# A change to a kernel

A Trainium2 kernel in raw Bass. Each change is traced through the code before it is run; then its result is given, and at the end why.

## The inputs

From the reference program:

~~~python
kernel_name = 'mk_sandwich_d1_jaxref_r8_7b3f67'
_drawn_inputs = setup_inputs
def setup_inputs(seed: int=0):
    np.random.seed(seed)
    _w = jnp.asarray
    def _L0_attn_setup():
        import jax, jax.numpy as jnp
        import numpy as np
        B, S, D, H, HD = (2, 256, 128, 16, 64)
        key = jax.random.key(seed)
        ks = jax.random.split(key, 5)
        sc = 1.0 / np.sqrt(D)
        return {'x': jax.random.normal(ks[0], (B, S, D), jnp.float32), 'Wq': jax.random.normal(ks[1], (D, H, HD), jnp.float32) * sc, 'bq': jnp.zeros((H, HD), jnp.float32), 'Wk': jax.random.normal(ks[2], (D, H, HD), jnp.float32) * sc, 'bk': jnp.zeros((H, HD), jnp.float32), 'Wv': jax.random.normal(ks[3], (D, H, HD), jnp.float32) * sc, 'bv': jnp.zeros((H, HD), jnp.float32), 'Wo': jax.random.normal(ks[4], (H, HD, D), jnp.float32) * (1.0 / np.sqrt(H * HD)), 'bo': jnp.zeros((D,), jnp.float32)}
    _L0_attn_in = _L0_attn_setup()
    def _L0_ffn_setup():
        import jax, jax.numpy as jnp
        import numpy as np
        D_MODEL, D_FF, RANK = (128, 512, 32)
        B, S = (4, 512)
        key = jax.random.key(seed)
        ks = jax.random.split(key, 7)
        return {'x': jax.random.normal(ks[0], (B, S, D_MODEL), dtype=jnp.float32), 'U1': jax.random.normal(ks[1], (D_MODEL, RANK), dtype=jnp.float32) * 0.02, 'V1': jax.random.normal(ks[2], (RANK, D_FF), dtype=jnp.float32) * 0.02, 'b1': jnp.zeros((D_FF,), dtype=jnp.float32), 'U2': jax.random.normal(ks[3], (D_FF, RANK), dtype=jnp.float32) * 0.02, 'V2': jax.random.normal(ks[4], (RANK, D_MODEL), dtype=jnp.float32) * 0.02, 'b2': jnp.zeros((D_MODEL,), dtype=jnp.float32)}
    _L0_ffn_in = _L0_ffn_setup()
    _d = {'L0_attn_x': _L0_attn_in['x'], 'L0_attn_Wq': _L0_attn_in['Wq'], 'L0_attn_bq': _L0_attn_in['bq'], 'L0_attn_Wk': _L0_attn_in['Wk'], 'L0_attn_bk': _L0_attn_in['bk'], 'L0_attn_Wv': _L0_attn_in['Wv'], 'L0_attn_bv': _L0_attn_in['bv'], 'L0_attn_Wo': _L0_attn_in['Wo'], 'L0_attn_bo': _L0_attn_in['bo'], 'L0_ffn_U1': _L0_ffn_in['U1'], 'L0_ffn_V1': _L0_ffn_in['V1'], 'L0_ffn_b1': _L0_ffn_in['b1'], 'L0_ffn_U2': _L0_ffn_in['U2'], 'L0_ffn_V2': _L0_ffn_in['V2'], 'L0_ffn_b2': _L0_ffn_in['b2']}
    _x0 = _d['L0_attn_x']
    _d['L0_attn_x'] = jax.random.normal(jax.random.fold_in(jax.random.key(seed), 1), (2, 2048, 128), dtype=_x0.dtype)
    del _x0
    return _d
def setup_inputs(seed=0):
    import zlib
    import numpy as np
    out = dict(_drawn_inputs(seed))
    spreads = {'L0_attn_bq': (0.0, 0.269),
     'L0_attn_bk': (0.0, 0.8),
     'L0_attn_bv': (0.0, 0.1),
     'L0_attn_bo': (0.0, 0.1),
     'L0_ffn_b1': (0.0, 0.408),
     'L0_ffn_b2': (0.0, 0.1)}
    factors = {'L0_ffn_U1': 8.0, 'L0_ffn_V1': 8.0, 'L0_ffn_U2': 3.36, 'L0_ffn_V2': 2.795}
    for name, (base, spread) in spreads.items():
        noise = np.random.default_rng([zlib.crc32(name.encode()), seed]).standard_normal(out[name].shape)
        drawn = base * np.exp(spread * noise) if base else spread * noise
        out[name] = jnp.asarray(drawn.astype(out[name].dtype))
    for name, factor in factors.items():
        out[name] = (out[name] * factor).astype(out[name].dtype)
    return out
~~~

## The kernel

This version passes the check below. Parts that the changes do not touch are left out, as marked.

~~~python
import concourse.bass as bass
from concourse import mybir
from contextlib import ExitStack
F32 = mybir.dt.float32
F32R = mybir.dt.float32r
ALU = mybir.AluOpType
ACT = mybir.ActivationFunctionType
AX = mybir.AxisListType
P = 128
B, S, D = 2, 2048, 128
H, HD = 16, 64
FF, RANK = 512, 32
EPS = 1e-5
PAIRS = H // 2
T = S // P
CH = 512
NC = S // CH
TC = CH // P
SCALE = float(HD) ** -0.5
UNITS = PAIRS * B
# ... lines 21 to 24 left out
RING = 8
Q_RING = 4
SHARE, GROUP = 192, 4
LEAD = 22
ADDS = T - 1
K_AT = {(0, 0): 0, (0, 6): 1, (1, 0): 2, (1, 6): 3}
V_AT = {(2, 0): 0, (2, 6): 1, (3, 0): 2, (3, 6): 3}
MERGE_AT, L_AT, DENOM_OUT_AT, RECIP_AT, NEG_MAX_AT, NORM_AT = 1, 2, 3, 5, 4, 7
# ... lines 33 to 38 stand in the diff
FFN_PE = dict(xT=7, p=9, h0=11, h1=12, h2=13, h3=14, q=16, z=18)
LOW, NORM3, OUT = 5, 9, 10
# ... lines 41 to 46 stand in the diff
    if d == LATE_WO_AT and G == CHUNKS - 1:
        return G - 1
    return None
def ffn_pe(n, half):
    return [(stage, g) for g in range(NG) for stage, at in FFN_PE.items() if 2 * FFN_BASE[g] + at == 2 * n + half]
def ffn_at(n, offset):
    return [g for g in range(NG) if FFN_BASE[g] + offset == n]
def spare_banks():
    out = {}
    def use(*key):
        out[key] = f"r{len(out) % 3}"
# ... lines 58 to 67 stand in the diff
                use("M", G + 1)
            if projected_at(G, d) is not None:
                use("Wo", projected_at(G, d))
        for stage, g in ffn_pe(n, 0):
            use(stage, g)
# ... lines 73 to 85 left out
SPARE = spare_banks()
def build(nc, x, Wq, bq, Wk, bk, Wv, bv, Wo, bo, U1, V1, b1, U2, V2, b2, out):
    x_v = x.rearrange("b (t p) d -> p (b t) d", p=P)
# ... lines 89 to 97 left out
    with ctx:
        def sb(name, shape, dt=F32):
            return ctx.enter_context(nc.sbuf_tensor(name, shape, dt))
        ident = sb("ident", [P, P])
        ones = sb("ones", [P, HD])
        m_all = sb("m_all", [P, 2, 2, CH])
        xnT = sb("xnT", [P, B * S])
        y_acc = sb("y_acc", [P, B * T, D])
        w_qkv = sb("w_qkv", [P, 2, 3, P])
        b_qk = sb("b_qk", [P, 2, 2])
        b_v = sb("b_v", [P, 2, P])
        w_o = sb("w_o", [P, 2, D])
        k_hi = sb("k_hi", [P, 2, S], F32R)
        k_lo = sb("k_lo", [P, 2, S], F32R)
        q_hi = sb("q_hi", [P, Q_RING, CH], F32R)
        q_lo = sb("q_lo", [P, Q_RING, CH], F32R)
        v_sb = sb("v_sb", [P, 2, T, P])
        probs = sb("probs", [P, RING, 2, CH])
        total = sb("total", [P, 2, 2, CH])
        denom = sb("denom", [P, 2, CH])
        denom_4 = sb("denom_4", [P, CH // 2])
        denom_col = sb("denom_col", [P, CH // HD])
        o_sb = sb("o_sb", [P, 2, CH])
        max_part = sb("max_part", [P, 2, 2, TC, NC])
# ... lines 122 to 133 stand in the diff
        u1 = sb("u1", [P, SPLIT])
        b1c = sb("b1c", [P, FF // P])
        u2 = sb("u2", [P, FF // P, RANK])
        v2 = sb("v2", [P, D])
        b2r = sb("b2r", [P, D])
        xn = sb("xn", [P, 2, TC, D])
        xnT2 = sb("xnT2", [P, 2, CH])
        q_parts = sb("q_parts", [P, 2, CH])
        z_sb = sb("z_sb", [P, 2, TC, D])
# ... lines 143 to 146 left out
        score_ps = [psum(f"score_ps{n}", [P, 2, CH]) for n in range(2)]
        spare_ps = psum("spare_ps", [P, 3, CH])
        o_ps = psum("o_ps", [P, CH])
# ... lines 150 to 163 stand in the diff
        f_names = """v1_high v1_split f_low f_ep1 f_ep2 f_ep3 ffn_w_in g_in0 g_in1 f_st1 f_mv1 f_rs1 f_yn f_x1 f_st2 f_mv2 f_rs2 f_xn f_xT_ps f_xT f_p_ps f_p
            f_h_ps f_h f_q_ps f_q f_z_ps f_z f_st3 f_mv3 f_rs3 f_zn f_out out_dma0 out_dma1""".split()
# ... lines 166 to 168 left out
        FFN_W_N = 16 * (3 + 3 + 1 + 1 + FF // P + 1)
        v1_third = v1_split[2 * RANK:SPLIT, :]
# ... lines 171 to 187 stand in the diff
                self.user = {}
            def take(self, name, kind, n):
                pe = self.pe
# ... lines 191 to 200 stand in the diff
                    pe.wait_ge(s["m_evac"], k + 1)
                elif was == "L":
                    pe.wait_ge(s["denom_copied"], k + 1)
                elif was == "Wo":
                    pe.wait_ge(s["y_done"], k + 1)
                elif was == "max":
                    pe.wait_ge(s["max_done"], k + 1)
                elif was == "o":
                    pe.wait_ge(s["o_copied"], k + 1)
                elif was in ("h0", "h1", "h2", "h3"):
                    pe.wait_ge(f["f_h"], k * (FF // P) + int(was[1]) + 1)
                elif was is not None:
                    pe.wait_ge(f[{"xT": "f_xT", "p": "f_low", "q": "f_q", "z": "f_z"}[was]], k + 1)
                self.user[name] = (kind, n)
                return bank[name]
            def project_k(self, u, c, name=None):
                pe, b, slot = self.pe, u % B, u // B % 2
# ... lines 218 to 227 stand in the diff
                last.then_inc(s["k_ps"], 1)
            def project_q(self, G, name=None):
                u, c = G // NC, G % NC
                b, slot = u % B, u // B % 2
                ps = self.take(name or SPARE["Q", G], "Q", G)
                cols = slice(b * S + c * CH, b * S + (c + 1) * CH)
                for h in range(2):
                    last = nc.tensor.matmul(ps[half(h), :], w_qkv[:, slot, 0, half(h)], xnT[:, cols], start=True, stop=True)
                last.then_inc(s["q_ps"], 1)
            def project_v(self, u, c, name=None):
                b, slot = u % B, u // B % 2
                ps = self.take(name or SPARE["V", u * NC + c], "V", u * NC + c)
                for t in range(TC):
                    for k in range(2):
                        at0 = b * S + c * CH + t * P + k * HD
                        last = nc.tensor.matmul(ps[half(k), t * P:(t + 1) * P], xnT[:, at0:at0 + HD],
                                                w_qkv[:, slot, 2, :], start=True, stop=True)
# ... lines 245 to 256 stand in the diff
                                            k_hi[half(h), b, kc * CH:(kc + 1) * CH], start=True, stop=True)
                last.then_inc(s["max_ready"], 1)
            def transpose_max(self, G, name=None):
# ... lines 260 to 278 stand in the diff
                    nc.tensor.matmul(score_ps[j][:, h, :], k_hi[half(h), b, keys], q_hi[half(h), G % Q_RING, :],
                                     start=False, stop=False, skip_group_check=True)
                for h in range(2):
                    nc.tensor.matmul(score_ps[j][:, h, :], k_hi[half(h), b, keys], q_lo[half(h), G % Q_RING, :],
                                     start=False, stop=False, skip_group_check=True)
                for h in range(2):
                    last = nc.tensor.matmul(score_ps[j][:, h, :], k_lo[half(h), b, keys], q_hi[half(h), G % Q_RING, :],
                                            start=False, stop=True, skip_group_check=True)
                last.then_inc(s["score_ready"], 1)
            def values(self, st):
                pe = self.pe
# ... lines 290 to 296 stand in the diff
                    last = nc.tensor.matmul(o_ps[half(h), :], v_sb[:, b, kt, half(h)], probs[:, st % RING, h, :],
                                            start=(kt == 0), stop=(kt == T - 1))
                last.then_inc(s["pv_done"], 1)
            def denominators(self, G):
                self.pe.wait_ge(s["sum_done"], (G + 1) * ADDS)
                self.pe.wait_ge(s["merge_done"], G + 1)
                ps = self.take(SPARE["L", G], "L", G)
                for h in range(2):
                    for k in range(2):
                        at = (2 * h + k) * 32
                        last = nc.tensor.matmul(ps[at:at + 32, 0:CH // 2], ones[:, 0:32],
                                                total[:, G % 2, h, k * (CH // 2):(k + 1) * (CH // 2)], start=True, stop=True)
                last.then_inc(s["denom_ps_ready"], 1)
            def last_denominators(self, G):
# ... lines 311 to 313 left out
                for h in range(2):
                    last = nc.tensor.matmul(ps[half(h), :], ones[:], total[:, G % 2, h, :], start=True, stop=True)
                last.then_inc(s["denom_ps_ready"], 1)
            def out_projection(self, G):
                self.pe.wait_ge(s["o_norm_done"], G + 1)
                ps = self.take(SPARE["Wo", G], "Wo", G)
                for t in range(TC):
                    for k in range(2):
                        at0 = t * P + k * HD
                        last = nc.tensor.matmul(ps[half(k), t * D:(t + 1) * D], o_sb[:, G % 2, at0:at0 + HD],
# ... lines 324 to 333 stand in the diff
                for stage, g in ffn_pe(n, half_step):
                    j, name = g % 2, SPARE[stage, g]
                    if stage == "xT":
                        pe.wait_ge(f["f_xn"], TC * (g + 1))
                        ps = self.take(name, "xT", g)
                        for t in range(TC):
                            last = nc.tensor.transpose(ps[:, t * P:(t + 1) * P], xn[:, j, t, :], ident[:])
                        last.then_inc(f["f_xT_ps"], 1)
# ... lines 342 to 355 left out
                    elif stage == "q":
                        ps = self.take(name, "q", g)
                        for k in range(FF // P):
                            pe.wait_ge(f["f_h"], g * (FF // P) + k + 1)
                            last = nc.tensor.matmul(ps[k * RANK:(k + 1) * RANK, :], u2[:, k, :], hT[:, k, :],
                                                    start=True, stop=True)
                        last.then_inc(f["f_q_ps"], 1)
                    else:
                        pe.wait_ge(f["f_q"], g + 1)
                        ps = self.take(name, "z", g)
                        for t in range(TC):
                            last = nc.tensor.matmul(ps[:, t * D:(t + 1) * D], q_parts[:, j, t * P:(t + 1) * P], v2[:],
                                                    start=True, stop=True)
                        last.then_inc(f["f_z_ps"], 1)
# ... lines 370 to 398 stand in the diff
                    me.transpose_max(G + 1)
                if projected_at(G, d) is not None:
                    me.out_projection(projected_at(G, d))
                me.ffn(n, 0)
# ... lines 403 to 424 left out
        def act_k(act, u, c, name=None):
            n = u * NC + c
            ps = bank[name or SPARE["K", n]]
            act.wait_ge(s["k_ps"], n + 1)
            if u >= 2 and c == 0:
                act.wait_ge(s["score_ready"], (u - 1) * NC * T)
                act.wait_ge(s["max_ready"], (u - 1) * NC * T)
            nc.scalar.activation(k_hi[:, u % B, c * CH:(c + 1) * CH], ps, ACT.Identity,
                                 bias=b_qk[:, u // B % 2, 1:2]).then_inc(s["k_hi_done"], 1)
        def act_q(act, G, name=None):
            ps = bank[name or SPARE["Q", G]]
            act.wait_ge(s["q_ps"], G + 1)
            if G >= Q_RING:
                act.wait_ge(s["score_ready"], (G - Q_RING + 1) * T)
            nc.scalar.activation(q_hi[:, G % Q_RING, :], ps, ACT.Identity,
                                 bias=b_qk[:, G // (B * NC) % 2, 0:1]).then_inc(s["q_hi_done"], 1)
        def act_m(act, G, name=None):
            act.wait_ge(s["m_ps"], G + 1)
            if G >= 2:
                act.wait_ge(s["m_out"], 16 * (G - 1))
# ... lines 445 to 452 stand in the diff
                act.wait_ge(m_dma[G % 2], 16 * (G // 2 + 1))
            nc.scalar.activation(score_ps[st % 2][:], m_all[:, G % 2], ACT.Copy).then_inc(s["seed_done"], 1)
        def act_exp(act, st):
            act.wait_ge(s["score_ready"], st + 1)
            if st >= RING:
                was = st - RING
                G, kt = was // T, was % T
                act.wait_ge(s["pv_done"], was + 1)
# ... lines 461 to 473 left out
        def act_ffn(act, n, half_step):
            for stage, g in ffn_pe(n, half_step):
# ... lines 476 to 489 left out
                elif stage in ("h0", "h1", "h2", "h3"):
# ... lines 491 to 494 left out
                    if g == 0 and k == 0:
                        act.wait_ge(s["pv_done"], (UNITS - 1) * NC * T)
                    nc.scalar.activation(hT[:, k, :], ps, ACT.Gelu_apprx_tanh, bias=b1c[:, k:k + 1]).then_inc(f["f_h"], 1)
                elif stage == "q":
                    act.wait_ge(f["f_q_ps"], g + 1)
# ... lines 500 to 527 stand in the diff
                    act_m(act, G + 1)
                act_ffn(act, n, 0)
                act_exp(act, 2 * n)
                act_exp(act, 2 * n + 1)
# ... lines 532 to 537 stand in the diff
                if d == L_AT and G:
# ... lines 539 to 542 left out
        def statistics(dve, tiles, slot, stats_sem, mv_sem, n):
            for t in range(TC):
                ins = nc.vector.bn_stats(ln_stats[:, slot, t, :], tiles[t])
            ins.then_inc(stats_sem, 1)
            dve.wait_ge(stats_sem, n + 1)
            for t in range(TC):
                ins = nc.vector.bn_aggr(ln_mv[:, slot, t, :], ln_stats[:, slot, t, :])
            ins.then_inc(mv_sem, 1)
        def normalise(dve, tiles, outs, slot, mv_sem, rstd_sem, out_sem, n):
            dve.wait_ge(mv_sem, n + 1)
            dve.wait_ge(rstd_sem, n + 1)
# ... lines 554 to 572 stand in the diff
            if u >= 2 and c == 0:
                dve.wait_ge(s["pv_done"], (u - 1) * NC * T)
# ... lines 575 to 581 stand in the diff
            nc.vector.reduce_max(max_part[:, G % 2, h, qt, kc:kc + 1], bank[max_bank(n, h)], AX.X).then_inc(s["max_done"], 1)
        def dve_neg_max(dve, G):
            dve.wait_ge(s["max_done"], 2 * T * (G + 1))
            if G == 0:
                dve.wait_ge(s["const_ready"], 3)
            if G >= 2:
                dve.wait_ge(s["m_ps"], G - 1)
            nc.vector.tensor_reduce(neg_max[:, G % 2, 0:2 * TC], max_part[:, G % 2].rearrange("p h q k -> p (h q) k"), AX.X, ALU.max,
                                    negate=True).then_inc(s["neg_max_done"], 1)
        def dve_k(dve, u, c, name=None):
            n = u * NC + c
            ps = bank[name or SPARE["K", n]]
            dve.wait_ge(s["k_hi_done"], n + 1)
            cols = slice(c * CH, (c + 1) * CH)
            nc.vector.scalar_tensor_tensor(k_lo[:, u % B, cols], ps, b_qk[:, u // B % 2, 1:2],
                                           k_hi[:, u % B, cols].bitcast(F32), ALU.add, ALU.subtract).then_inc(s["k_split"], 1)
        def dve_q(dve, G, name=None):
            ps = bank[name or SPARE["Q", G]]
            dve.wait_ge(s["q_hi_done"], G + 1)
            nc.vector.scalar_tensor_tensor(q_lo[:, G % Q_RING, :], ps, b_qk[:, G // (B * NC) % 2, 0:1],
                                           q_hi[:, G % Q_RING, :].bitcast(F32), ALU.add, ALU.subtract).then_inc(s["q_split"], 1)
# ... lines 603 to 609 left out
        def dve_merge(dve, G):
# ... lines 611 to 613 left out
            nc.vector.tensor_reduce(total[:, G % 2, 0, 0:SHARE], part_sum[:].rearrange("p g n -> p n g"),
                                    AX.X, ALU.add).then_inc(s["merge_done"], 1)
# ... lines 616 to 618 left out
        def norm(eng, G):
            eng.wait_ge(s["denom_dma"], 32 * (G + 1))
            eng.wait_ge(s["o_copied"], G + 1)
# ... lines 622 to 632 stand in the diff
        def dve_z(dve, n):
            for g in ffn_at(n, NORM3):
# ... lines 635 to 638 left out
                nc.vector.tensor_tensor(z_sb[:, j], bank[SPARE["z", g]].rearrange("p (t d) -> p t d", t=TC),
                                        b2r[:].unsqueeze(1).to_broadcast([P, TC, D]), ALU.add).then_inc(f["f_z"], 1)
# ... lines 641 to 667 left out
        def dve_low(dve, n):
            for g in ffn_at(n, LOW):
                j = g % 2
                if g == 0:
                    dve.wait_ge(f["v1_high"], 1)
                    nc.vector.tensor_tensor(v1_third, v1_f32[2 * RANK:SPLIT], v1_third.bitcast(F32),
                                            ALU.subtract).then_inc(f["v1_split"], 2)
                dve.wait_ge(f["f_p"], g + 1)
# ... lines 676 to 714 stand in the diff
                    dve_max(dve, 2 * n + LEAD, 1)
# ... lines 716 to 762 left out
            nc.gpsimd.tensor_tensor(others(total[:, G % 2]), so_far, others(probs[:, st % RING]), ALU.add).then_inc(s["sum_done"], 1)
        def inverse_deviation(pool, slot, mv_ready, added, rstd_ready, n):
            pool.wait_ge(mv_ready, n + 1)
            nc.gpsimd.tensor_scalar(ln_var[:, slot, :], ln_mv[:, slot, :, 1], EPS, None, ALU.add).then_inc(added, 1)
            pool.wait_ge(added, n + 1)
            nc.gpsimd.tensor_tensor(ln_rstd[:, slot, :], ln_var[:, slot, :], minus_half[:], ALU.pow).then_inc(rstd_ready, 1)
# ... lines 769 to 775 left out
        def pool_program(pool):
            nc.gpsimd.memset(minus_half[:], -0.5).then_inc(s["half_ready"], 1)
            pool.wait_ge(s["half_ready"], 1)
            nc.gpsimd.memset(ident[:], 0.0).then_inc(s["ident_ready"], 1)
            pool.wait_ge(s["ident_ready"], 1)
            nc.gpsimd.affine_select(out=ident[:], in_=ident[:], compare_op=ALU.not_equal, fill=1.0, base=0,
                                    pattern=[[-1, P]], channel_multiplier=1).then_inc(s["const_ready"], 1)
# ... lines 783 to 793 stand in the diff
                    pool_add(pool, st)
# ... lines 795 to 813 stand in the diff
                sp.wait_ge(s["seed_done"], (G - 1) * T)
            sp.dma_start(m_dram[G % 2], max_rows[:, G % 2, :]).then_inc(s["m_out"], 16)
            sp.wait_ge(s["m_out"], 16 * (G + 1))
            sp.dma_start(m_all[:, G % 2].rearrange("p h n -> p (h n)"),
                         m_dram[G % 2].rearrange("r n -> (r n)").partition_broadcast(P)).then_inc(m_dma[G % 2], 16)
# ... lines 819 to 829 left out
        def sp_ffn_weights(sp):
# ... lines 831 to 838 left out
            sp.dma_start(b2r[:], b2.partition_broadcast(P)).then_inc(f["ffn_w_in"], 16)
        def sp_ffn(sp, n):
            for g in ffn_at(n, OUT):
# ... lines 842 to 867 stand in the diff
                    sp_denom_out(sp, G - 1)
# ... lines 869 to 910 left out
~~~

## The check

Each version is built for the chip and then run in the instruction-level simulator with its race detector on. The run must end, and the outputs must be finite and agree with the reference within bounds. A version can fail by a data race, a semaphore race, a deadlock, NaN or inf, wrong values, a read of memory that it has not written, or a refusal by the build. The simulator fills memory that was never written with NaN and refuses most reads of bytes that still belong to an earlier tile.

## Change 1, to the kernel above

~~~diff
--- before.py
+++ after.py
@@ -33,6 +33,11 @@
 Q_AT, M_AT = 4, 5
 WO_AT, LATE_NORM_AT, LATE_WO_AT = 1, 6, 7
 WEIGHTS_AT = 2
+FIRST_K_AT = {(1, 0): 0, (1, 5): 1, (1, 7): 2, (2, 5): 3}
+FIRST_V_AT = {(2, 7): 0, (3, 0): 1, (3, 3): 2, (3, 5): 3}
+OWN_V_AT = {(0, 0): 1, (0, 1): 2, (0, 2): 3}
+LATE_X_AT = {7: 4, 9: 5, 11: 6, 19: 7}
+LATE_STATISTICS, LATE_RSTD, LATE_NORMALISE = 4, 3, 2
 NG = B * NC
 FFN_BASE = [488, 492, 496, 500, 504, 508, 512, 515]
 NORM1, X1, NORM2 = 0, 1, 2
@@ -41,6 +46,14 @@
 END_L, END_WO, END_Y = DOUBLES + 1, DOUBLES + 2, DOUBLES + 2
 LAST = FFN_BASE[-1] + OUT + 1
 SPLIT = 3 * RANK
+def keys_at(u, c, d):
+    at = K_AT if u else FIRST_K_AT
+    return (u + 1, at[c, d]) if (c, d) in at and u + 1 < UNITS else None
+def values_at(u, c, d):
+    if u == 0 and (c, d) in OWN_V_AT:
+        return 0, OWN_V_AT[c, d]
+    at = V_AT if u else FIRST_V_AT
+    return (u + 1, at[c, d]) if (c, d) in at and u + 1 < UNITS else None
 def projected_at(G, d):
     if d == WO_AT and G >= 2:
         return G - 2
@@ -58,10 +71,14 @@
     for n in range(LAST):
         G, u, c, d = n // PER_CHUNK, n // (PER_CHUNK * NC), n // PER_CHUNK % NC, n % PER_CHUNK
         if n < DOUBLES:
-            if (c, d) in K_AT and u + 1 < UNITS:
-                use("K", (u + 1) * NC + K_AT[c, d])
-            if (c, d) in V_AT and u + 1 < UNITS:
-                use("V", (u + 1) * NC + V_AT[c, d])
+            if n in LATE_X_AT:
+                use("xnT", LATE_X_AT[n])
+            if keys_at(u, c, d):
+                v, k = keys_at(u, c, d)
+                use("K", v * NC + k)
+            if values_at(u, c, d):
+                v, k = values_at(u, c, d)
+                use("V", v * NC + k)
             if d == Q_AT and G + 2 < CHUNKS:
                 use("Q", G + 2)
             if d == M_AT and G + 1 < CHUNKS:
@@ -122,12 +139,14 @@
         neg_max = sb("neg_max", [P, 2, HD])
         max_rows = sb("max_rows", [2 * TC, 2, P])
         part_sum = sb("part_sum", [P, T // GROUP, SHARE])
-        ln_stats = sb("ln_stats", [P, 3, TC, 6])
-        ln_mv = sb("ln_mv", [P, 3, TC, 2])
-        ln_rstd = sb("ln_rstd", [P, 3, TC])
-        ln_var = sb("ln_var", [P, 3, TC])
+        ln_stats = sb("ln_stats", [P, 4, TC, 6])
+        ln_mv = sb("ln_mv", [P, 4, TC, 2])
+        ln_rstd = sb("ln_rstd", [P, 4, TC])
+        ln_shift = sb("ln_shift", [P, 4, TC])
+        ln_var = sb("ln_var", [P, 4, TC])
         minus_half = sb("minus_half", [P, TC])
         xg = sb("xg", [P, 2, TC, D])
+        bo_sb = sb("bo_sb", [P, D])
         v1_split = sb("v1_split", [SPLIT, FF], F32R)
         p_split = sb("p_split", [SPLIT, 2, CH], F32R)
         v1_f32 = sb("v1_f32", [SPLIT, FF])
@@ -150,14 +169,14 @@
         bank = {"s00": score_ps[0][:, 0, :], "s01": score_ps[0][:, 1, :], "s10": score_ps[1][:, 0, :],
                 "s11": score_ps[1][:, 1, :], "r0": spare_ps[:, 0, :], "r1": spare_ps[:, 1, :], "r2": spare_ps[:, 2, :],
                 "o": o_ps[:]}
-        names = """half_ready ident_ready const_ready x_in0 x_in1 x_late0 x_late1 eps_added stats_done mv_done rstd_done xn_done
-            xnT_ps_ready xnT_done y_init w_in0 w_in1 k_ps q_ps v_ps m_ps k_hi_done q_hi_done k_split q_split v_done
-            m_evac m_out m_dma0 m_dma1 banks_open seed_done score_ready exp_done pv_done sum_done part_done merge_done denom_ps_ready
+        names = """half_ready ident_ready const_ready x_in0 x_in1 x_in2 x_in3 x_in4 x_in5 x_in6 x_in7 bo_in
+            eps_added minus_mean stats_done mv_done rstd_done xn_done
+            xnT_ps_ready xnT_done first_copied first_split w_in0 w_in1 k_ps q_ps v_ps m_ps k_hi_done q_hi_done k_split q_split v_done
+            m_evac m_out m_dma0 m_dma1 seed_done score_ready exp_done pv_done sum_done part_done merge_done denom_ps_ready
             denom_copied col_dma recip_done scratch_dma denom_dma o_copied o_norm_done wo_ps_ready y_done max_ready max_done
             neg_max_done""".split()
         s = {n: ctx.enter_context(nc.semaphore(n)) for n in names}
-        x_in = [s["x_in0"], s["x_in1"]]
-        x_late = [s["x_late0"], s["x_late1"]]
+        x_in = [s[f"x_in{g}"] for g in range(NG)]
         w_in = [s["w_in0"], s["w_in1"]]
         m_dma = [s["m_dma0"], s["m_dma1"]]
         W_DMA_N = 7 * 16
@@ -171,17 +190,27 @@
         pT = [p_split[:, j, :] for j in range(2)]
         pT_low = [p_split[RANK:2 * RANK, j, :] for j in range(2)]
         hT = v_sb[:, 0].rearrange("p t n -> p (t n)").rearrange("p (f n) -> p f n", f=FF // P)
-        first_xn = probs[:].rearrange("p r h n -> p r (h n)")[:, :, 0:CH].rearrange("p r (t d) -> p r t d", t=TC)
-        late_x = [first_xn[:, 2 + j] for j in range(2)]
+        first_probs = probs[:].rearrange("p r h n -> p r (h n)")
+        first_xn = first_probs[:, :, 0:CH].rearrange("p r (t d) -> p r t d", t=TC)
+        def normalised_x(g):
+            return first_xn[:, g] if g < NC else xn[:, g % 2]
+        def first_f32(kind, c):
+            return first_probs[:, c, CH:2 * CH] if kind == "K" else z_sb[:, c].rearrange("p t d -> p (t d)")
         def half(h):
             return slice(h * HD, (h + 1) * HD)
-        FIRST_MAX_BANKS = [("r0", "r1"), ("s00", "s01"), ("s10", "s11")]
-        FIRST_XT_BANK = ["s00", "s01"] * 2 + ["o"] * 4
-        FIRST_K_BANK = ["s10", "s11", "r0", "r1"]
-        FIRST_V_BANK = ["s00", "s01", "s10", "s11"]
-        LATE_X_AFTER = {3: 4, 7: 5, 11: 6, 15: 7}
+        FIRST_XT_BANK = ["o", "s10"] * 2
+        FIRST_K_BANK = ["s11", "r2"] * 2
+        FIRST_Q_BANK = ["r2", "s11"]
+        FIRST_V_BANK = "s10"
+        FIRST_MAX_BANKS = [("r0", "r1"), ("s00", "s01")] * (T // 2 + 1) + [("o", "r2"), ("r0", "r1")] * ((LEAD - T) // 2 - 1)
+        FIRST_COPIES = [("K", 0), ("Q", 0), ("K", 1), ("K", 2), ("K", 3), ("Q", 1)]
+        def copied(kind, n):
+            return FIRST_COPIES.index((kind, n)) + 1
         def max_bank(n, h):
-            return FIRST_MAX_BANKS[n % 3][h] if n < LEAD else SPARE["max", 2 * n + h]
+            return FIRST_MAX_BANKS[n][h] if n < LEAD else SPARE["max", 2 * n + h]
+        def max_step(n):
+            qt, kc = n % T // NC, n % NC
+            return (n // T, qt, kc) if n >= T else (0, kc, qt)
         class Pe:
             def __init__(self, pe):
                 self.pe = pe
@@ -191,10 +220,12 @@
                 was, k = self.user.get(name, (None, 0))
                 if was == "xnT":
                     pe.wait_ge(s["xnT_done"], k + 1)
+                elif was == "K" and k < NC or was == "Q" and k < 2:
+                    pe.wait_ge(s["first_copied"], copied(was, k))
                 elif was == "K":
-                    pe.wait_ge(s["k_split"], k + 1)
+                    pe.wait_ge(s["k_split"], k - NC + 1)
                 elif was == "Q":
-                    pe.wait_ge(s["q_split"], k + 1)
+                    pe.wait_ge(s["q_split"], k - 1)
                 elif was == "V":
                     pe.wait_ge(s["v_done"], k + 1)
                 elif was == "M":
@@ -218,10 +249,8 @@
                 ps = self.take(name or SPARE["K", u * NC + c], "K", u * NC + c)
                 if c == 0:
                     pe.wait_ge(w_in[slot], W_DMA_N * (u // B // 2 + 1))
-                if u == 0:
-                    pe.wait_ge(s["xnT_done"], c + 1)
-                elif u == 1 and c == 0:
-                    pe.wait_ge(s["xnT_done"], NG)
+                if u < B:
+                    pe.wait_ge(s["xnT_done"], u * NC + c + 1)
                 cols = slice(b * S + c * CH, b * S + (c + 1) * CH)
                 for h in range(2):
                     last = nc.tensor.matmul(ps[half(h), :], w_qkv[:, slot, 1, half(h)], xnT[:, cols], start=True, stop=True)
@@ -245,12 +274,12 @@
                 last.then_inc(s["v_ps"], 1)
             def max_pair(self, n):
                 pe = self.pe
-                G, u, b = n // T, n // (T * NC), n // (T * NC) % B
-                qt, kc = n % T // NC, n % NC
+                G, qt, kc = max_step(n)
+                u, b = G // NC, G // NC % B
                 ps = [self.take(max_bank(n, h), "max", 2 * n + h) for h in range(2)]
                 if n % T == 0:
                     pe.wait_ge(s["q_hi_done"], G + 1)
-                if n % (T * NC) < NC:
+                if n % (T * NC) < NC or n < T:
                     pe.wait_ge(s["k_hi_done"], u * NC + kc + 1)
                 for h in range(2):
                     last = nc.tensor.matmul(ps[h], q_hi[half(h), G % Q_RING, qt * P:(qt + 1) * P],
@@ -260,19 +289,15 @@
                 ps = self.take(name or SPARE["M", G], "M", G)
                 self.pe.wait_ge(s["neg_max_done"], G + 1)
                 nc.tensor.matmul(ps[0:HD, 0:P], neg_max[:, G % 2, :], ident[:], start=True, stop=True).then_inc(s["m_ps"], 1)
-            def open_banks(self):
-                for j in range(2):
-                    for h in range(2):
-                        ps = self.take(f"s{j}{h}", None, 0)
-                        last = nc.tensor.matmul(ps, k_hi[half(h), 0, 0:P], q_hi[half(h), 0, :], start=True, stop=True)
-                last.then_inc(s["banks_open"], 1)
             def scores(self, st):
                 pe = self.pe
                 G, kt, u, b, j = st // T, st % T, st // (T * NC), st // (T * NC) % B, st % 2
-                if kt == 0:
-                    pe.wait_ge(s["q_split"], G + 1)
-                if st % (T * NC) == 0:
-                    pe.wait_ge(s["k_split"], (u + 1) * NC)
+                if kt == 0 and G >= 2:
+                    pe.wait_ge(s["q_split"], G - 1)
+                elif kt == 0:
+                    pe.wait_ge(s["first_split"], max(copied("K", NC - 1), copied("Q", G)))
+                if st % (T * NC) == 0 and u:
+                    pe.wait_ge(s["k_split"], u * NC)
                 pe.wait_ge(s["seed_done"], st + 1)
                 keys = slice(kt * P, (kt + 1) * P)
                 for h in range(2):
@@ -290,7 +315,9 @@
                 G, kt, u, b = st // T, st % T, st // (T * NC), st // (T * NC) % B
                 if kt == 0:
                     self.take("o", "o", G)
-                if st % (T * NC) == 0:
+                if u == 0 and kt % TC == 0:
+                    pe.wait_ge(s["v_done"], kt // TC + 1)
+                elif st % (T * NC) == 0:
                     pe.wait_ge(s["v_done"], (u + 1) * NC)
                 pe.wait_ge(s["exp_done"], st + 1)
                 for h in range(2):
@@ -324,10 +351,10 @@
                                                 w_o[:, G // (B * NC) % 2, :], start=True, stop=True)
                 last.then_inc(s["wo_ps_ready"], 1)
             def transpose_x(self, g):
-                ps = self.take(FIRST_XT_BANK[g], "xnT", g)
+                ps = self.take(FIRST_XT_BANK[g] if g < NC else SPARE["xnT", g], "xnT", g)
                 self.pe.wait_ge(s["xn_done"], TC * (g + 1))
                 for t in range(TC):
-                    last = nc.tensor.transpose(ps[:, t * P:(t + 1) * P], first_xn[:, g % 2, t, :], ident[:])
+                    last = nc.tensor.transpose(ps[:, t * P:(t + 1) * P], normalised_x(g)[:, t, :], ident[:])
                 last.then_inc(s["xnT_ps_ready"], 1)
             def ffn(self, n, half_step):
                 pe = self.pe
@@ -370,29 +397,38 @@
         def pe_program(pe):
             me = Pe(pe)
             pe.wait_ge(s["const_ready"], 1)
-            for g in range(NC):
-                me.transpose_x(g)
-                if g:
-                    me.project_k(0, g - 1, FIRST_K_BANK[g - 1])
-            me.project_k(0, NC - 1, FIRST_K_BANK[NC - 1])
-            me.project_q(0, "r2")
-            for c in range(NC):
-                me.project_v(0, c, FIRST_V_BANK[c])
-            for n in range(LEAD):
+            me.transpose_x(0)
+            me.project_k(0, 0, FIRST_K_BANK[0])
+            me.project_q(0, FIRST_Q_BANK[0])
+            me.transpose_x(1)
+            me.max_pair(0)
+            me.max_pair(1)
+            me.project_k(0, 1, FIRST_K_BANK[1])
+            me.max_pair(2)
+            me.transpose_x(2)
+            me.max_pair(3)
+            me.max_pair(4)
+            me.project_k(0, 2, FIRST_K_BANK[2])
+            me.max_pair(5)
+            me.transpose_x(3)
+            me.max_pair(6)
+            me.project_k(0, 3, FIRST_K_BANK[3])
+            for n in range(7, LEAD):
                 me.max_pair(n)
-                if n == 2:
-                    me.project_q(1, "r2")
-                if n in LATE_X_AFTER:
-                    me.transpose_x(LATE_X_AFTER[n])
+                if n == 8:
+                    me.project_q(1, FIRST_Q_BANK[1])
+                if n == 10:
+                    me.project_v(0, 0, FIRST_V_BANK)
                 if n == T:
                     me.transpose_max(0, "r2")
-            me.open_banks()
             for n in range(DOUBLES):
                 G, u, c, d = n // PER_CHUNK, n // (PER_CHUNK * NC), n // PER_CHUNK % NC, n % PER_CHUNK
-                if (c, d) in K_AT and u + 1 < UNITS:
-                    me.project_k(u + 1, K_AT[c, d])
-                if (c, d) in V_AT and u + 1 < UNITS:
-                    me.project_v(u + 1, V_AT[c, d])
+                if n in LATE_X_AT:
+                    me.transpose_x(LATE_X_AT[n])
+                if keys_at(u, c, d):
+                    me.project_k(*keys_at(u, c, d))
+                if values_at(u, c, d):
+                    me.project_v(*values_at(u, c, d))
                 if d == Q_AT and G + 2 < CHUNKS:
                     me.project_q(G + 2)
                 if d == M_AT and G + 1 < CHUNKS:
@@ -445,8 +481,10 @@
             nc.scalar.activation(max_rows[:, G % 2, :], bank[name or SPARE["M", G]][0:2 * TC, 0:P], ACT.Copy).then_inc(s["m_evac"], 1)
         def act_seed(act, st):
             G = st // T
-            if st < 2:
-                act.wait_ge(s["banks_open"], 1)
+            if st == 0:
+                act.wait_ge(s["max_done"], 2 * (T + 2))
+            elif st == 1:
+                act.wait_ge(s["v_done"], 1)
             else:
                 act.wait_ge(s["exp_done"], st - 1)
             if st % T < 2:
@@ -500,28 +538,46 @@
                     if g >= 2:
                         act.wait_ge(f["f_z_ps"], g - 1)
                     nc.scalar.activation(q_parts[:, j, :], ps, ACT.Copy).then_inc(f["f_q"], 1)
+        def act_x(act, g):
+            act.wait_ge(s["rstd_done"], g + 1)
+            if g >= NC + 2:
+                act.wait_ge(s["xnT_ps_ready"], g - 1)
+            for t in range(TC):
+                nc.scalar.activation(normalised_x(g)[:, t, :], y_acc[:, g * TC + t, :], ACT.Identity,
+                                     bias=ln_shift[:, g % NC, t:t + 1], scale=ln_rstd[:, g % NC, t:t + 1]).then_inc(s["xn_done"], 1)
+        def act_xnT(act, g):
+            act.wait_ge(s["xnT_ps_ready"], g + 1)
+            ps = bank[FIRST_XT_BANK[g] if g < NC else SPARE["xnT", g]]
+            nc.scalar.activation(xnT[:, g * CH:(g + 1) * CH], ps, ACT.Copy).then_inc(s["xnT_done"], 1)
+        def act_copy(act, kind, c, name):
+            at = 1 if kind == "K" else 0
+            nc.scalar.activation(first_f32(kind, c), bank[name], ACT.Identity, bias=b_qk[:, 0, at:at + 1]).then_inc(s["first_copied"], 1)
         def act_program(act):
-            for g in range(NC):
-                act.wait_ge(s["xnT_ps_ready"], g + 1)
-                nc.scalar.activation(xnT[:, g * CH:(g + 1) * CH], bank[FIRST_XT_BANK[g]], ACT.Copy).then_inc(s["xnT_done"], 1)
-                if g:
-                    act_k(act, 0, g - 1, FIRST_K_BANK[g - 1])
-            act_k(act, 0, NC - 1, FIRST_K_BANK[NC - 1])
-            act_q(act, 0, "r2")
-            act.wait_ge(s["y_init"], 16)
-            nc.scalar.activation(y_acc[:, 1:B * T, :], y_acc[:, 0:1, :].to_broadcast([P, B * T - 1, D]),
-                                 ACT.Copy).then_inc(s["y_init"], 1)
-            act_q(act, 1, "r2")
-            for g in range(NC, NG):
-                act.wait_ge(s["xnT_ps_ready"], g + 1)
-                nc.scalar.activation(xnT[:, g * CH:(g + 1) * CH], bank[FIRST_XT_BANK[g]], ACT.Copy).then_inc(s["xnT_done"], 1)
+            weights(act, 0)
+            act_x(act, 0)
+            act_x(act, 1)
+            act_xnT(act, 0)
+            act_k(act, 0, 0, FIRST_K_BANK[0])
+            act_copy(act, "K", 0, FIRST_K_BANK[0])
+            act_q(act, 0, FIRST_Q_BANK[0])
+            act_copy(act, "Q", 0, FIRST_Q_BANK[0])
+            for c in range(1, NC):
+                act_xnT(act, c)
+                if c + 1 < NC:
+                    act_x(act, c + 1)
+                act_k(act, 0, c, FIRST_K_BANK[c])
+                act_copy(act, "K", c, FIRST_K_BANK[c])
+            act_q(act, 1, FIRST_Q_BANK[1])
+            act_copy(act, "Q", 1, FIRST_Q_BANK[1])
             act_m(act, 0, "r2")
             act_seed(act, 0)
             act_seed(act, 1)
             for n in range(DOUBLES):
                 G, u, c, d = n // PER_CHUNK, n // (PER_CHUNK * NC), n // PER_CHUNK % NC, n % PER_CHUNK
-                if (c, d) in K_AT and u + 1 < UNITS:
-                    act_k(act, u + 1, K_AT[c, d])
+                if n in LATE_X_AT:
+                    act_xnT(act, LATE_X_AT[n])
+                if keys_at(u, c, d):
+                    act_k(act, *keys_at(u, c, d))
                 if d == Q_AT and G + 2 < CHUNKS:
                     act_q(act, G + 2)
                 if d == M_AT and G + 1 < CHUNKS:
@@ -532,6 +588,8 @@
                 if n + 1 < DOUBLES:
                     act_seed(act, 2 * n + 2)
                     act_seed(act, 2 * n + 3)
+                if n + LATE_NORMALISE in LATE_X_AT:
+                    act_x(act, LATE_X_AT[n + LATE_NORMALISE])
                 act_ffn(act, n, 1)
                 if d == 0 and G:
                     act_o(act, G - 1)
@@ -554,19 +612,11 @@
             for t in range(TC):
                 nc.vector.tensor_scalar(outs[t], tiles[t], ln_mv[:, slot, t, 0:1], ln_rstd[:, slot, t:t + 1],
                                         ALU.subtract, ALU.mult).then_inc(out_sem, 1)
-        def x_tiles(g):
-            return [(xg[:, g % 2] if g < NG - 2 else late_x[g % 2])[:, t, :] for t in range(TC)]
         def dve_x_statistics(dve, g):
-            if g < NG - 2:
-                dve.wait_ge(x_in[g % 2], 16 * (g // 2 + 1))
-            else:
-                dve.wait_ge(x_late[g % 2], 16)
-            statistics(dve, x_tiles(g), g % 2, s["stats_done"], s["mv_done"], g)
-        def dve_x_normalise(dve, g):
-            if g >= 2:
-                dve.wait_ge(s["xnT_ps_ready"], g - 1)
-            normalise(dve, x_tiles(g), [first_xn[:, g % 2, t, :] for t in range(TC)], g % 2,
-                      s["mv_done"], s["rstd_done"], s["xn_done"], g)
+            dve.wait_ge(x_in[g], 16)
+            if g >= NC:
+                dve.wait_ge(s["xn_done"], TC * (g - NC + 1))
+            statistics(dve, [y_acc[:, g * TC + t, :] for t in range(TC)], g % NC, s["stats_done"], s["mv_done"], g)
         def dve_v(dve, u, c, name=None):
             ps = bank[name or SPARE["V", u * NC + c]]
             dve.wait_ge(s["v_ps"], u * NC + c + 1)
@@ -575,7 +625,7 @@
             nc.vector.tensor_tensor(v_sb[:, u % B, c * TC:(c + 1) * TC, :], ps.rearrange("p (t n) -> p t n", t=TC),
                                     b_v[:, u // B % 2, :].unsqueeze(1).to_broadcast([P, TC, P]), ALU.add).then_inc(s["v_done"], 1)
         def dve_max(dve, n, h):
-            G, qt, kc = n // T, n % T // NC, n % NC
+            G, qt, kc = max_step(n)
             dve.wait_ge(s["max_ready"], n + 1)
             if n % T == 0 and h == 0 and G >= 2:
                 dve.wait_ge(s["neg_max_done"], G - 1)
@@ -622,11 +672,14 @@
             eng.tensor_tensor(o_sb[:, G % 2], o_sb[:, G % 2], denom[:, G % 2], ALU.mult).then_inc(s["o_norm_done"], 1)
         def dve_y(dve, G):
             dve.wait_ge(s["wo_ps_ready"], G + 1)
-            if G == 0:
-                dve.wait_ge(s["y_init"], 17)
             g = G // NC % B * NC + G % NC
             part = y_acc[:, g * TC:(g + 1) * TC, :]
-            nc.vector.tensor_tensor(part, bank[SPARE["Wo", G]].rearrange("p (t n) -> p t n", t=TC), part, ALU.add).then_inc(s["y_done"], 1)
+            so_far = part
+            if G < B * NC:
+                dve.wait_ge(s["bo_in"], 16)
+                dve.wait_ge(s["xn_done"], TC * (g + 1))
+                so_far = bo_sb[:].unsqueeze(1).to_broadcast([P, TC, D])
+            nc.vector.tensor_tensor(part, bank[SPARE["Wo", G]].rearrange("p (t n) -> p t n", t=TC), so_far, ALU.add).then_inc(s["y_done"], 1)
         def tiles(g):
             x1 = y_acc[:, g * TC:(g + 1) * TC, :]
             return x1, [x1[:, t, :] for t in range(TC)], [z_sb[:, g % 2, t, :] for t in range(TC)]
@@ -676,39 +729,29 @@
                 nc.vector.tensor_tensor(pT_low[j], bank[SPARE["p", g]][RANK:2 * RANK, :], pT_low[j].bitcast(F32),
                                         ALU.subtract).then_inc(f["f_low"], 1)
         def dve_program(dve):
-            dve_x_statistics(dve, 0)
-            for g in range(1, NC):
+            for g in range(NC):
                 dve_x_statistics(dve, g)
-                dve_x_normalise(dve, g - 1)
-            dve_x_normalise(dve, NC - 1)
-            for c in range(NC):
-                dve_k(dve, 0, c, FIRST_K_BANK[c])
-            for c in range(NC):
-                dve_v(dve, 0, c, FIRST_V_BANK[c])
-            dve_q(dve, 0, "r2")
             for n in range(LEAD):
                 for h in range(2):
                     dve_max(dve, n, h)
-                if n == 5:
-                    dve_q(dve, 1, "r2")
-                if n + 2 in LATE_X_AFTER:
-                    dve_x_statistics(dve, LATE_X_AFTER[n + 2])
-                if n in LATE_X_AFTER:
-                    dve_x_normalise(dve, LATE_X_AFTER[n])
                 if n == T - 1:
                     dve_neg_max(dve, 0)
+                if n == T + 1:
+                    dve_v(dve, 0, 0, FIRST_V_BANK)
             for n in range(DOUBLES):
                 G, u, c, d = n // PER_CHUNK, n // (PER_CHUNK * NC), n // PER_CHUNK % NC, n % PER_CHUNK
-                if (c, d) in V_AT and u + 1 < UNITS:
-                    dve_v(dve, u + 1, V_AT[c, d])
+                if values_at(u, c, d):
+                    dve_v(dve, *values_at(u, c, d))
                 dve_low(dve, n)
                 if projected_at(G, d) is not None:
                     dve_y(dve, projected_at(G, d))
                 more = 2 * n + LEAD < STEPS
                 if more:
                     dve_max(dve, 2 * n + LEAD, 0)
-                if (c, d) in K_AT and u + 1 < UNITS:
-                    dve_k(dve, u + 1, K_AT[c, d])
+                if keys_at(u, c, d):
+                    dve_k(dve, *keys_at(u, c, d))
+                if n + LATE_STATISTICS in LATE_X_AT:
+                    dve_x_statistics(dve, LATE_X_AT[n + LATE_STATISTICS])
                 if d == Q_AT and G + 2 < CHUNKS:
                     dve_q(dve, G + 2)
                 if more:
@@ -783,11 +826,26 @@
             nc.gpsimd.memset(ones[:], 1.0).then_inc(s["const_ready"], 1)
             nc.gpsimd.memset(neg_max[:], 0.0).then_inc(s["const_ready"], 1)
             def first_rstd(g):
-                inverse_deviation(pool, g % 2, s["mv_done"], s["eps_added"], s["rstd_done"], g)
-            for g in range(NG):
+                slot = g % NC
+                pool.wait_ge(s["mv_done"], g + 1)
+                if g >= NC:
+                    pool.wait_ge(s["xn_done"], TC * (g - NC + 1))
+                nc.gpsimd.tensor_scalar(ln_var[:, slot, :], ln_mv[:, slot, :, 1], EPS, None, ALU.add).then_inc(s["eps_added"], 1)
+                nc.gpsimd.tensor_scalar(ln_shift[:, slot, :], ln_mv[:, slot, :, 0], -1.0, None, ALU.mult).then_inc(s["minus_mean"], 1)
+                pool.wait_ge(s["eps_added"], g + 1)
+                nc.gpsimd.tensor_tensor(ln_rstd[:, slot, :], ln_var[:, slot, :], minus_half[:], ALU.pow).then_inc(s["minus_mean"], 1)
+                pool.wait_ge(s["minus_mean"], 2 * (g + 1))
+                nc.gpsimd.tensor_tensor(ln_shift[:, slot, :], ln_shift[:, slot, :], ln_rstd[:, slot, :], ALU.mult).then_inc(s["rstd_done"], 1)
+            for g in range(NC):
                 first_rstd(g)
+            for kind, c in FIRST_COPIES:
+                pool.wait_ge(s["first_copied"], copied(kind, c))
+                hi, lo = (k_hi[:, 0, c * CH:(c + 1) * CH], k_lo[:, 0, c * CH:(c + 1) * CH]) if kind == "K" else (q_hi[:, c, :], q_lo[:, c, :])
+                nc.gpsimd.tensor_tensor(lo, first_f32(kind, c), hi.bitcast(F32), ALU.subtract).then_inc(s["first_split"], 1)
             for n in range(DOUBLES):
                 G, u, c, d = n // PER_CHUNK, n // (PER_CHUNK * NC), n // PER_CHUNK % NC, n % PER_CHUNK
+                if n + LATE_RSTD in LATE_X_AT:
+                    first_rstd(LATE_X_AT[n + LATE_RSTD])
                 if d == NORM_AT and 0 < G < CHUNKS - 1:
                     norm(pool, G - 1)
                 for st in (2 * n, 2 * n + 1):
@@ -795,19 +853,19 @@
                 pool_ffn(pool, n)
             for n in range(DOUBLES, LAST):
                 pool_ffn(pool, n)
-        def sp_weights(sp, i):
+        def weights(queue, i):
             if i >= 2:
                 done = (i - 1) * B * NC
-                sp.wait_ge(s["k_split"], done)
-                sp.wait_ge(s["q_split"], done)
-                sp.wait_ge(s["v_done"], done)
-                sp.wait_ge(s["wo_ps_ready"], done)
+                queue.wait_ge(s["k_split"], done - NC)
+                queue.wait_ge(s["q_split"], done - 2)
+                queue.wait_ge(s["v_done"], done)
+                queue.wait_ge(s["wo_ps_ready"], done)
             j = i % 2
             for dst, src in ((w_qkv[:, j, 1, :], wk_v[i]), (b_qk[:, j, 1:2], bk_v[i].unsqueeze(1)),
                              (w_qkv[:, j, 0, :], wq_v[i]), (b_qk[:, j, 0:1], bq_v[i].unsqueeze(1)),
                              (w_qkv[:, j, 2, :], wv_v[i]), (b_v[:, j, :], bv_v[i].partition_broadcast(P)),
                              (w_o[:, j, :], wo_v[i])):
-                sp.dma_start(dst, src).then_inc(w_in[j], 16)
+                queue.dma_start(dst, src).then_inc(w_in[j], 16)
         def sp_m(sp, G):
             sp.wait_ge(s["m_evac"], G + 1)
             if G >= 2:
@@ -842,26 +900,18 @@
                 sp.wait_ge(f["f_out"], g + 1)
                 sp.dma_start(out_v[:, g * TC:(g + 1) * TC, :], z_sb[:, g % 2]).then_inc(out_dma[g % 2], 16)
             for g in ffn_at(n, NORM1 - 1):
-                if g == 0:
-                    sp.wait_ge(s["xn_done"], TC * NG)
                 if g >= 2:
                     sp.wait_ge(f["f_x1"], g - 1)
                 sp.dma_start(xg[:, g % 2], x_v[:, g * TC:(g + 1) * TC, :]).then_inc(g_in[g % 2], 16)
         def sp_program(sp):
-            for g in range(NG - 2):
-                if g >= 2:
-                    sp.wait_ge(s["xn_done"], TC * (g - 1))
-                sp.dma_start(xg[:, g % 2], x_v[:, g * TC:(g + 1) * TC, :]).then_inc(x_in[g % 2], 16)
-                if g == 1:
-                    sp_weights(sp, 0)
-                    for j in range(2):
-                        sp.dma_start(late_x[j], x_v[:, (NG - 2 + j) * TC:(NG - 1 + j) * TC, :]).then_inc(x_late[j], 16)
-                    sp.dma_start(y_acc[:, 0, :], bo.partition_broadcast(P)).then_inc(s["y_init"], 16)
+            for g in range(NG):
+                sp.dma_start(y_acc[:, g * TC:(g + 1) * TC, :], x_v[:, g * TC:(g + 1) * TC, :]).then_inc(x_in[g], 16)
+            sp.dma_start(bo_sb[:], bo.partition_broadcast(P)).then_inc(s["bo_in"], 16)
             sp_m(sp, 0)
             for n in range(DOUBLES):
                 G, u, c, d = n // PER_CHUNK, n // (PER_CHUNK * NC), n // PER_CHUNK % NC, n % PER_CHUNK
                 if u % B == 0 and c == 2 and d == WEIGHTS_AT and u // B + 1 < PAIRS:
-                    sp_weights(sp, u // B + 1)
+                    weights(sp, u // B + 1)
                 if n == DOUBLES - 2 * NC * PER_CHUNK:
                     sp_ffn_weights(sp)
                 if d == DENOM_OUT_AT and G:
~~~

### Trace

1. The diff, in order.
   - New schedules `FIRST_K_AT`, `FIRST_V_AT`, `OWN_V_AT` and `LATE_X_AT`, with the helpers `keys_at` and `values_at`. `spare_banks` gains "xnT" uses.
   - LN buffers go from 3 to 4 slots. `ln_shift` and `bo_sb` are new.
   - Semaphores: `x_in2..7`, `bo_in`, `minus_mean`, `first_copied` and `first_split` come in. `banks_open`, `y_init` and `x_late*` go.
   - `first_f32` copies live in `probs` slots 0..3 (second half) and `z_sb`. The FIRST_* bank tables are new. `max_step` transposes the first 16 steps.
   - `take`, `project_k`, `max_pair`, `scores` and `values` get new wait counts. `open_banks` is removed.
   - The PE, ACT, DVE, Pool and SP preludes are rewritten. x is loaded into `y_acc`, `dve_y` adds `bo_sb` for the first 8 chunks, and weights 0 go on the ACT queue.

2. Bank tables. `FIRST_MAX_BANKS` has 2*(16//2+1)=18 entries plus 2*((22-16)//2-1)=4, so 22 = LEAD. Steps 0..17 alternate r0/r1 and s00/s01, 18 and 20 use o/r2, and 19 and 21 use r0/r1. Step 17 is the last on s00/s01, and `act.wait_ge(s["max_done"], 2 * (T + 2))` is 36, which covers steps 0..17. That closes the seed of step 0 against the readers.

3. Prelude takes.
   - r2: Q0, K1 (waits first_copied 2), K3 (waits copied K1 = 3), M0 (waits 5), max 18 (waits m_evac 1), max 20.
   - s11: K0, K2 (waits 1), Q1 (waits 4).
   - s10: xT1, xT3 (waits xnT_done 2), V0 (waits xnT_done 4).
   - o: xT0, xT2, max 18, max 20.

   ACT emits copies in the order K0, Q0, K1, K2, K3, Q1, which is `FIRST_COPIES`.

4. Could the prelude deadlock? PE reaches xT2 after max 2 and needs xn_done 12. ACT gives it in `act_x(act, 2)`, right after xnT1, which needs only xT1. xT3 needs `act_x(3)`, after xnT2. DVE finishes the four statistics before its maxima, and Pool computes four rstds first. `max_pair(4)` needs k_hi_done 2, and K1 is projected before it. `transpose_max` needs neg_max, issued after DVE step 15. `dve_v` at n=17 follows `project_v` at n=10. No cycle appears.

5. Max steps: n=0..3 gives kc=0 and qt=0..3; n=15 gives qt=3, kc=3. Every `max_part` cell is filled once, and the extra `n < T` wait covers each new kc.

6. Copies against exp. `first_f32("K", c)` occupies probs[c, 1]. Step 0 scores wait first_split ≥ max(5, 2) = 5, so Pool has read all four K copies before score_ready, hence before exp writes probs. `first_xn` in the other half was transposed before K3. Chunk 1 waits 6 for Q1. Pool takes only SBUF operands here, which is legal for GpSimd.

7. Counts. dve_k now starts at unit 1: `k - NC + 1` for k=4 is 1, `u * NC` for u=1 is 4. dve_q starts at G=2: `G - 1` is 1. Weights i=2: done=8, k_split 4, q_split 6. All consistent.

8. Late x: n=7,9,11,19 for g=4..7, with statistics four steps earlier, rstd three and normalise two. K for unit 1 comes at n=8,13,15,21, each after its transpose. Statistics g=4 overwrite slot 0 after xn_done 4; `ln_shift` waits the same. `minus_mean` takes two increments per g and the wait is 2(g+1). Xn buffer reuse at g=6 waits xnT_ps_ready 5, which covers g=4.

9. y_acc: each load has its own semaphore. `dve_y` for G<8 waits bo_in 16 and xn_done TC*(g+1), so x is read before being replaced by the projection plus bias. The reload into xg serves the residual later.

10. Is the loss of `open_banks` covered? `scores` uses `start=False` on every matmul over a bank that ACT seeded with -max. The Trainium skill's PSUM page states that ScalarE writes do not touch the written bits, and that a matmul without first_mm overwrites where the bit is clear. So every column of s00, s01, s10 and s11 must have its bit set by the last PE use.
   - s00/s01: max 17 writes all 512 columns on 128 partitions with start=True; set.
   - s11: `project_q(1)` writes `ps[half(h), :]`, 512 columns on each half; set.
   - s10: the last use is `project_v(0, 0, FIRST_V_BANK)`.

11. `project_v` by hand on s10. t=0 writes columns 0..127 on both halves with `start=True`; t=1 writes 128..255 with `start=True`; then t=2 and t=3 (384..511). The PSUM page says each first_mm matmul clears the bits of the whole 2 KiB bank in the quadrants it writes, so t=1 clears what t=0 set. After t=3 only columns 384..511 have bits set in all four quadrants; columns 0..383 are clear. The data remain, which is why V itself is read correctly.

12. Does anything reset s10 before the scores of step 1? After n=10 the PE uses r, s00/s01, o and (none) s10; `FIRST_MAX_BANKS` names no s10. The loop's spare banks are r0..r2. `act_seed(1)` waits v_done 1, then writes `m_all` by ScalarE, leaving bits as they are. In the old code `open_banks` wrote all four banks full width at this point.

13. Consequence: for st=1, h=0, the first matmul `k_hi × q_hi` overwrites columns 0..383 instead of adding to -max, and sets the bits; the two following matmuls add. Scores for key tile 1, head 0 of unit 0, queries 0..383 therefore lack the maximum. Exp gives finite values: scaled scores are of a few units, so no inf. These 128 keys weigh e^max too much in both the values and the sum, while the other 15 tiles carry -max. The attention of that head leans on one tile. From step 3 on, the bits are full and results are right.

14. Size: with a maximum of about 4 to 5 after scaling, the factor is of order 100. One of 16 heads in 384 of 4096 rows changes by a few tenths of a value's spread, a few hundredths in the output. The bounds are not printed; hi/lo splitting suggests tight ones.

15. Weighing: orderings in steps 3 to 9 close, and the written-bit loss on s10 holds on every schedule with no race or NaN attached. The forecast is finite wrong values, with doubt only over the bounds and the exact bit model in the simulator.

Verdict before the run: it gives wrong values (chance of passing: 20 in 100).

### Result

The version deadlocked.

~~~text
DeadlockException: Deadlock detected!
simulate(): machine quiescent with 5 timeline(s) still parked — deadlock:
  Core 0: DVE waits for PE, PE waits for DVE.
  Core 0: DVE is stuck at I-12942 (EventSemaphore, just before kernel.py:632): max_ready (Sem154) is 48 and must be >= 49. PE I-19578 (Matmult, kernel.py:285) would add 1, but comes 2 instructions after I-19576, where PE is stuck; 975 more instructions would add to it.
  Core 0: PE is stuck at I-19576 (EventSemaphore, just before kernel.py:285): k_split (Sem130) is 1 and must be >= 2. DVE I-12945 (TensorScalarPtr, kernel.py:646) would add 1, but comes 2 instructions after I-12942, where DVE is stuck; 58 more instructions would add to it.
  Core 0: PL is stuck at I-1145 (EventSemaphore, just before kernel.py:806): exp_done (Sem139) is 26 and must be >= 27. ACT I-4508 (Activation, kernel.py:501) would add 1, but comes 2 instructions after I-4506, where ACT is stuck; 997 more instructions would add to it.
  Core 0: SP is stuck at I-72 (DMACopy, kernel.py:882): recip_done (Sem147) is 0 and must be >= 1. DVE I-12949 (Reciprocal, kernel.py:668) would add 1, but comes 4 instructions after I-12942, where DVE is stuck; 62 more instructions would add to it.
  Core 0: ACT is stuck at I-4506 (EventSemaphore, just before kernel.py:501): score_ready (Sem138) is 26 and must be >= 27. PE I-19585 (Matmult, kernel.py:310) would add 1, but comes 8 instructions after I-19576, where PE is stuck; 997 more instructions would add to it.
~~~

## Trying a fix

PE holds max step 48 at `k_split` 2; DVE, asked for that 2 two instructions later, waits for `max_ready` 49. Double n=13 is (c, d) = (1, 5), where `FIRST_K_AT` sets K 5. Since `M_AT` is 5, `spare_banks` deals K, M, max 96, max 97, and over three banks max 97 gets K's. `max_pair` takes both banks first, while DVE runs `dve_max(..., 0)` before `dve_k`. A repair must leave nothing between K and its maxima; (2, 5) repeats the slip. Offset 6, as in `K_AT`, keeps the PE, ACT and DVE order. Steps 10 to 13 also found s10's missing bits: V goes to "o" and Q 1 to s10, so full-width projections Q 1 and K 2 come last on s10 and s11.

~~~diff
--- before.py
+++ after.py
@@ -34,5 +34,5 @@
 WO_AT, LATE_NORM_AT, LATE_WO_AT = 1, 6, 7
 WEIGHTS_AT = 2
-FIRST_K_AT = {(1, 0): 0, (1, 5): 1, (1, 7): 2, (2, 5): 3}
+FIRST_K_AT = {(1, 0): 0, (1, 6): 1, (1, 7): 2, (2, 6): 3}
 FIRST_V_AT = {(2, 7): 0, (3, 0): 1, (3, 3): 2, (3, 5): 3}
 OWN_V_AT = {(0, 0): 1, (0, 1): 2, (0, 2): 3}
@@ -201,6 +201,6 @@
         FIRST_XT_BANK = ["o", "s10"] * 2
         FIRST_K_BANK = ["s11", "r2"] * 2
-        FIRST_Q_BANK = ["r2", "s11"]
-        FIRST_V_BANK = "s10"
+        FIRST_Q_BANK = ["r2", "s10"]
+        FIRST_V_BANK = "o"
         FIRST_MAX_BANKS = [("r0", "r1"), ("s00", "s01")] * (T // 2 + 1) + [("o", "r2"), ("r0", "r1")] * ((LEAD - T) // 2 - 1)
         FIRST_COPIES = [("K", 0), ("Q", 0), ("K", 1), ("K", 2), ("K", 3), ("Q", 1)]
~~~

K 5 and K 7 now fall in doubles 14 and 22, directly before their maxima, so max h1 gets the third bank. K 7 precedes max step 67, its first user, in double 22, and ACT evacuates it first there. V 0 on "o" is released by `dve_v` at 17, before max 18 takes the bank. The risk is left-out PE order around the late transposes, or a later fault not yet reached; both look smaller than the two closed. Chance of passing: 80 in 100.

The patched version passed the check.

The pass confirms that no cycle remains and that values agree; the patched version was not run on a chip. It cures the deadlock. The bank move was not tested alone, so its need is not proven. The try's "A repair must leave nothing between K and its maxima" is too strict: putting `dve_k` before `dve_max(..., 0)` on the DVE queue would also take this release out from behind the wait, though that was not run. The maxima's draws stand in left-out lines and were inferred. K 5 and K 7 come one double later, and max 18 now waits for V's evacuation. `act_seed` for step 1 keeps a `v_done` wait that s10 no longer needs, which could go.

## Why change 1 failed

The rule comes from the code and the message: a bank may recur in a step's draws only if its release does not stand, on its queue, behind a wait for the instruction that takes it. The old `K_AT` places, d = 0 and 6, draw no M. A chip would hang too: each queue waits on a semaphore that only the other's later instruction raises, and the Trainium skill's page on debugging hangs lists unsatisfiable waits as a cause.

The trace in hindsight. Step 4 tested only the prelude for a cycle. Step 8 reached "K for unit 1 comes at n=8,13,15,21, each after its transpose" and went on without counting bank draws at those steps. Step 12 named "The loop's spare banks are r0..r2" but never ran the rotation. Most of it was printed; the max draws in `spare_banks` and the place of `max_pair` in the PE loop stand in lines left out.

Step 14's size for the error is an estimate, not run. Step 15 said the orderings of steps 3 to 9 close; step 8's did not.

Steps 10 to 13 found a second fault that the code and the PSUM page support: `project_v` leaves only the last 128 columns' bits set in s10. The deadlock ended the run before any output was compared, so no finite wrong result was shown. The patched version lacks it: `project_q(1, ...)` now writes s10 last, all 512 columns on each half, and V goes to "o", which no seed uses.

To carry over. When a change moves work among steps that draw banks from a small rotation, count every draw in each changed step, and where a bank recurs compare its releasing instruction's place on its queue with what that queue waits for first.
